# A change to a kernel

A Trainium2 kernel in raw Bass. Each change is traced through the code before it is run; then its result is given, and at the end why.

## The inputs

The reference program's inputs, by name, type and shape:

~~~text
x: float32 [64, 64, 256]
ctx_2048: float32 [64, 64, 256]
L0_attn_Wq: float32 [256, 2048]
L0_attn_Wk: float32 [256, 512]
L0_attn_Wv: float32 [256, 512]
L0_attn_Wo: float32 [2048, 256]
L0_xattn_wq: float32 [256, 2048]
L0_xattn_wk: float32 [256, 512]
L0_xattn_wv: float32 [256, 512]
L0_xattn_wo: float32 [2048, 256]
L0_xattn_wk_ctx: float32 [256, 512]
L0_xattn_wv_ctx: float32 [256, 512]
L0_xattn_q_norm_w: float32 [128]
L0_xattn_k_norm_w: float32 [128]
L0_ffn_w_gate: float32 [1024, 256]
L0_ffn_w_up: float32 [1024, 256]
L0_ffn_w_down: float32 [256, 1024]
L1_attn_q_weight: float32 [256, 256]
L1_attn_k_weight: float32 [256, 256]
L1_attn_v_weight: float32 [256, 256]
L1_attn_o_weight: float32 [256, 256]
L1_attn_q_bias: float32 [256]
L1_attn_k_bias: float32 [256]
L1_attn_v_bias: float32 [256]
L1_attn_o_bias: float32 [256]
L1_xattn_Wq: float32 [256, 256]
L1_xattn_Wk: float32 [64, 256]
L1_xattn_Wv: float32 [64, 256]
L1_xattn_Wfc: float32 [256, 256]
L1_xattn_bfc: float32 [256]
L1_ffn_input2: float32 [256, 256]
L1_ffn_scale: float32 []
L1_ffn_scale1: float32 []
~~~

## The kernel

This version passes the check below. Parts that the changes do not touch are left out, as marked.

~~~python
import concourse.bass as bass
from concourse import mybir
from contextlib import ExitStack
F32 = mybir.dt.float32
F32R = mybir.dt.float32r
BF16 = mybir.dt.bfloat16
FP8 = mybir.dt.float8e4
ALU = mybir.AluOpType
ACT = mybir.ActivationFunctionType
AX = mybir.AxisListType
D = 256
C = D // 128
S = 64
# ... lines 14 to 17 left out
def nth(turn, per_turn, k, unit=1):
    return turn * (per_turn * unit) + (k * unit + 1)
def hold(engine, passed):
    engine.sem_inc(passed, 1)
def product(pe, out, left, right, start, stop):
    pe.matmul(out, left[0], right[0], start=start, stop=False)
    pe.matmul(out, left[0], right[1], start=False, stop=False)
    return pe.matmul(out, left[1], right[0], start=False, stop=stop)
def parts(split):
    return split(0), split(1)
# ... lines 28 to 44 left out
class Shared:
    def __init__(self, nc, ctx, t, turns):
        self.nc, self.t, self.turns = nc, t, turns
        self.x = ctx.enter_context(nc.sbuf_tensor("sh_x", [128, NT, D], F32))
        self.bank = [ctx.enter_context(nc.psum_tensor(f"bank{b}", [128, 512], F32)) for b in range(8)]
        self.ident = ctx.enter_context(nc.sbuf_tensor("sh_ident", [128, 128], F32))
# ... lines 51 to 58 left out
def residual_stats(dve, sh, turn, n_tiles, y, y_ready, res_ready, stats_ready, meanvar_ready, norm_done):
    dve.wait_ge(norm_done, nth(turn, 1, 0))
    for r in range(n_tiles):
        dve.wait_ge(y_ready, nth(turn, n_tiles, r + 1))
        dve.tensor_tensor(sh.res[:, r:r + 1, :], y[r].rearrange("p (a n) -> p a n", a=1),
                          sh.x[:, bass.ds(turn * n_tiles + r, 1), :], ALU.add).then_inc(res_ready, 1)
    for r in range(n_tiles):
        dve.wait_ge(res_ready, nth(turn, n_tiles, r + 1))
        dve.bn_stats(sh.stats[:, r, :], sh.res[:, r, :]).then_inc(stats_ready, 1)
    for r in range(n_tiles):
        dve.wait_ge(stats_ready, nth(turn, n_tiles, r + 1))
        hold(dve, sh.passed_dve)
        dve.bn_aggr(sh.meanvar[:, r, :], sh.stats[:, r, :]).then_inc(meanvar_ready, 1)
def normalise(pool, sh, turn, n_tiles, meanvar_ready, norm_step, norm_done):
# ... lines 73 to 83 left out
    pool.tensor_tensor(sh.x[:, bass.ds(turn * n, n), :], sh.res[:, 0:n, :],
                       sh.shift[:, 0:n].unsqueeze(2).to_broadcast([128, n, D]), ALU.subtract).then_inc(norm_step, 1)
    pool.wait_ge(norm_step, nth(turn, 5, 5))
    pool.sem_inc(norm_done, 1)
def self_attention_block(nc, sh):
    t = sh.t
    H, G, HD = 16, 4, 128
    R = H // G
# ... lines 92 to 94 left out
    with ExitStack() as ctx:
        def sb(name, shape, dt=F32):
            return ctx.enter_context(nc.sbuf_tensor("a_" + name, shape, dt))
        def sem(name):
            s = nc.alloc_semaphore("a_" + name)
            looped.append(s)
            return s
# ... lines 102 to 108 left out
        xT = sb("xT", [128, 2, C, T2], F32R)
# ... lines 110 to 117 left out
        with nc.sbuf_tensor("a_stage", [128, 2, C * H * HD], F32) as stage:
# ... lines 119 to 125 left out
        bA, bS, bP, bO, bY = sh.bank[0:2], sh.bank[2], sh.bank[3], sh.bank[4:6], sh.bank[6:8]
# ... lines 127 to 138 left out
        x_high = sem("x_high")
        x_low = sem("x_low")
# ... lines 141 to 155 left out
        y_ready = sem("y_ready")
        res_ready, stats_ready, meanvar_ready = sem("res_ready"), sem("stats_ready"), sem("meanvar_ready")
        norm_step, norm_done = sem("norm_step"), sem("norm_done")
        block = ctx.enter_context(nc.Block())
        n_turns = sh.turns // 2
        @block.sync
        def _(sp):
# ... lines 163 to 165 left out
            sp.dma_start(xT_in[:, :, :], t["xT"][0]).then_inc(xT_loaded, 16)
            sp.dma_start(raw_q, t["L0_attn_Wq"].rearrange("(c p) n -> p c n", p=128)).then_inc(w_loaded[1], 16)
            sp.dma_start(cos[:, :], t["cosT"]).then_inc(tables_loaded, 16)
            sp.dma_start(sh.ident[:, :], t["ident"]).then_inc(tables_loaded, 16)
# ... lines 170 to 172 left out
            with sp.Fori(1, n_turns) as i:
                sp.wait_ge(x_low, nth(i - 1, 1, 1))
                sp.dma_start(xT_in[:, :, :], t["xT"][bass.ds(i, 1), :, :, :].rearrange("a p c n -> (a p) c n")).then_inc(xT_loaded, 16)
        @block.tensor
        def _(pe):
# ... lines 178 to 232 left out
            def project_out(i, g):
                pe.wait_ge(o_low, nth(i, 2 * G, 2 * g + 2))
                if g == 0:
                    pe.wait_ge(res_ready, nth(i, 2, 0))
                for r in range(2):
# ... lines 238 to 240 left out
                    if g == G - 1:
                        last.then_inc(y_ready, 1)
            def turn(now, before):
                if before is not None:
                    scores(before, 0)
                if now is not None:
                    pe.wait_ge(x_low, nth(now, 1, 1))
# ... lines 248 to 279 left out
        def _(dve):
            dve.wait_ge(tables_loaded, 32)
            for k, (folded, raw) in enumerate(((folded_k, raw_k), (folded_q, raw_q))):
                dve.wait_ge(w_loaded[k], 16)
                for c in range(C):
                    halves = raw[:, c, :].rearrange("p (h a e) -> p h a e", a=2, e=HD // 2)
                    out = folded[:, c, :].rearrange("p (h a e) -> p h a e", a=2, e=HD // 2)
                    dve.tensor_tensor(out[:, :, 0, :], halves[:, :, 0, :], halves[:, :, 1, :], ALU.subtract).then_inc(w_folded, 1)
# ... lines 288 to 291 left out
            def low_x(i):
                dve.wait_ge(x_high, nth(i, 1, 1))
                dve.tensor_tensor(xT[:, 1], xT_in[:, :, :], xT[:, 0].bitcast(F32), ALU.subtract).then_inc(x_low, 1)
# ... lines 295 to 310 left out
            def maximum(i, g):
# ... lines 312 to 315 left out
                dve.tensor_tensor(probs[:, g % 2, :].rearrange("p (a k) -> p a k", k=S), sc,
                                  mx[:, g % 2, :].unsqueeze(2).to_broadcast([128, 8, S]), ALU.subtract).then_inc(scores_used, 1)
# ... lines 318 to 323 left out
            def low_o(i, g):
                for b in range(2):
                    dve.wait_ge(o_taken, nth(i, 2 * G, 2 * g + b + 1))
                    dve.tensor_tensor(of_batch(1, g, b), bO[b][:, :].rearrange("p (r h q) -> p r h q", r=2, h=R),
                                      of_batch(0, g, b).bitcast(F32), ALU.subtract).then_inc(o_low, 1)
# ... lines 329 to 355 left out
        def _(act):
# ... lines 357 to 362 left out
            def high_x(i):
                act.wait_ge(xT_loaded, nth(i, 1, 1, 16))
                act.wait_ge(proj_ready, nth(i, 12, 0))
                act.copy(xT[:, 0], xT_in[:, :, :]).then_inc(x_high, 1)
            def take_v(i, r):
                act.wait_ge(proj_ready, nth(i, 12, 10 + r + 1))
                act.wait_ge(o_ready, nth(i, 2 * G, 0))
                act.copy(v[:, r, :], bA[r][:, :]).then_inc(proj_act, 1)
# ... lines 371 to 373 left out
            def take_pT(i, g):
                act.wait_ge(pT_ready, nth(i, G, g + 1))
                act.copy(pT[:, g % 2, :, :], bP[:, :].rearrange("p (r n) -> p r n", r=2)).then_inc(pT_taken, 1)
            def take_o(i, g):
                for b in range(2):
                    act.wait_ge(o_ready, nth(i, 2 * G, 2 * g + b + 1))
                    act.copy(of_batch(0, g, b), bO[b][:, :].rearrange("p (r h q) -> p r h q", r=2, h=R)).then_inc(o_taken, 1)
# ... lines 381 to 401 left out
        def _(pool):
# ... lines 403 to 406 left out
            with pool.Fori(0, n_turns) as i:
                for g in range(G):
                    pool.wait_ge(rs_ready, nth(i, G, g + 1))
                    pr = probs[:, g % 2, :].rearrange("p (a k) -> p a k", k=S)
                    pool.tensor_tensor(pr, pr, rs[:, g % 2, :].unsqueeze(2).to_broadcast([128, 8, S]), ALU.mult).then_inc(probs_ready, 1)
                normalise(pool, sh, i, 2, meanvar_ready, norm_step, norm_done)
def cross_attention_block(nc, sh):
    t = sh.t
    H, G, HD = 16, 4, 128
    R = H // G
# ... lines 417 to 422 left out
    with ExitStack() as ctx:
        looped = []
        def sb(name, shape, dt=F32):
            return ctx.enter_context(nc.sbuf_tensor("b_" + name, shape, dt))
        def sem(name):
            s = nc.alloc_semaphore("b_" + name)
            looped.append(s)
            return s
# ... lines 431 to 441 left out
        x_in = sb("x_in", [128, D])
        xT = sb("xT", [128, 2, C, 128], F32R)
# ... lines 444 to 447 left out
        with nc.sbuf_tensor("b_stage_q", [128, C, H * HD], F32) as stage:
# ... lines 449 to 462 left out
        with nc.sbuf_tensor("b_stage_o", [128, H, D], F32) as stage:
            full_o = stage[:, :, :]
        oT = sb("oT", [128, 2, H, 128], F32R)
        bA, bT, bS, bP, bO, bY = sh.bank[0:2], sh.bank[2:4], sh.bank[4], sh.bank[5], sh.bank[6], sh.bank[7]
# ... lines 467 to 475 left out
        x_low = sem("x_low")
        o_low = sem("o_low")
        x_in_ready = sem("x_in_ready")
# ... lines 479 to 489 left out
        turned = sem("turned")
# ... lines 491 to 502 left out
        y_ready = sem("y_ready")
        res_ready, stats_ready, meanvar_ready = sem("res_ready"), sem("stats_ready"), sem("meanvar_ready")
        norm_step, norm_done = sem("norm_step"), sem("norm_done")
# ... lines 506 to 514 left out
        def _(sp):
# ... lines 516 to 528 left out
            with sp.Fori(1, sh.turns) as i:
                sp.wait_ge(ctx_low, nth(i - 1, 1, 1))
                sp.dma_start(ctx_in[:, :, :], t["ctxT"][bass.ds(i, 1)].rearrange("a p c n -> (a p) c n")).then_inc(ctx_loaded, 16)
        @block.tensor
        def _(pe):
            pe.wait_ge(w_ready, len(pieces) - 1)
            pe.wait_ge(masks_ready, 2)
            def turn_x(i):
                pe.wait_ge(x_in_ready, nth(i, 1, 1))
# ... lines 538 to 540 left out
                last.then_inc(turned, 1)
# ... lines 542 to 549 left out
            def q_proj(i, g):
                project(i, Q + g, xT, wq[:, :, :, g * R * HD:(g + 1) * R * HD])
            def turn_unit(i, unit):
# ... lines 553 to 555 left out
                for h in range(R):
                    last = pe.transpose(bT[j % 2][:, h * 128:(h + 1) * 128], rows[:, unit, h * 128:(h + 1) * 128], sh.ident[:, :])
                last.then_inc(turned, 1)
# ... lines 559 to 568 left out
            def transpose_probs(i, g):
                pe.wait_ge(probs_ready, nth(i, G, g + 1))
                pe.wait_ge(pT_taken, nth(i, G, g))
                for j in range(4):
                    last = pe.transpose(bP[:, j * 128:(j + 1) * 128], probs[:, g % 2, j * 128:(j + 1) * 128], sh.ident[:, :])
# ... lines 574 to 582 left out
            def project_out(i, g):
                pe.wait_ge(o_low, nth(i, G, g + 1))
                if g == 0:
                    pe.wait_ge(res_ready, nth(i, 1, 0))
                for h in range(g * R, (g + 1) * R):
                    last = product(pe, bY[:, 0:D], parts(lambda a: oT[:, a, h, :]), parts(lambda a: wo[:, a, h, :]),
                                   start=(h == 0), stop=(h == H - 1))
                if g == G - 1:
                    last.then_inc(y_ready, 1)
            def turn(now, before):
                if before is not None:
                    scores(before, 0)
                if now is not None:
# ... lines 596 to 598 left out
                    pe.wait_ge(x_low, nth(now, 1, 1))
                    project(now, K, xT, wk)
# ... lines 601 to 611 left out
                if now is not None:
                    project(now, VC, ctxT, wvc)
                    project(now, V, xT, wv)
# ... lines 615 to 630 left out
            with pe.Fori(1, sh.turns) as i:
                turn(i, i - 1)
            turn(None, sh.turns - 1)
        @block.vector
        def _(dve):
# ... lines 636 to 638 left out
            for n in range(2):
                dve.tensor_tensor(rope_a[:, n, :], cos, norm_w[:, n, :], ALU.mult).then_inc(tables, 1)
                for a in range(2):
                    dve.tensor_tensor(rope_b[:, n, a * HALF:(a + 1) * HALF], sin[:, a * HALF:(a + 1) * HALF],
                                      norm_w[:, n, (1 - a) * HALF:(2 - a) * HALF], ALU.mult).then_inc(tables, 1)
            dve.wait_ge(tables, 6)
            def low_ctx(i):
                dve.wait_ge(ctx_high, nth(i, 1, 1))
                dve.tensor_tensor(ctxT[:, 1], ctx_in[:, :, :], ctxT[:, 0].bitcast(F32), ALU.subtract).then_inc(ctx_low, 1)
            def low_x(i):
                dve.wait_ge(turned_taken, nth(i, NU + 1, 1))
                dve.tensor_tensor(xT[:, 1], bT[0][:, 0:D].rearrange("p (c n) -> p c n", c=C), xT[:, 0].bitcast(F32),
                                  ALU.subtract).then_inc(x_low, 1)
            def low_o(i, g):
                dve.wait_ge(o_taken, nth(i, G, g + 1))
                heads = slice(g * R, (g + 1) * R)
                dve.tensor_tensor(oT[:, 1, heads].rearrange("p h (b q) -> p b h q", b=2),
                                  bO[:, :].rearrange("p (b h q) -> p b h q", b=2, h=R),
                                  oT[:, 0, heads].bitcast(F32).rearrange("p h (b q) -> p b h q", b=2), ALU.subtract).then_inc(o_low, 1)
            def rope(i, unit):
# ... lines 659 to 661 left out
                dve.wait_ge(turned, nth(i, NU + 1, 0))
                dve.wait_ge(normed, nth(i, NU, max(unit - 1, 0)))
                if unit == KC:
                    dve.tensor_tensor(slot.rearrange("p (h e) -> p h e", h=R), src.rearrange("p (h e) -> p h e", h=R),
                                      norm_w[:, 1, :].unsqueeze(1).to_broadcast([128, R, HD]), ALU.mult).then_inc(roped_part, 1)
                    return
                w = 1 if unit == K else 0
                dve.tensor_tensor(slot.rearrange("p (h e) -> p h e", h=R), src.rearrange("p (h e) -> p h e", h=R),
                                  rope_a[:, w, :].unsqueeze(1).to_broadcast([128, R, HD]), ALU.mult).then_inc(roped_part, 1)
                sw = swapped[:, unit % 2, :].rearrange("p (h a e) -> p h a e", a=2, e=HALF)
                sr = src.rearrange("p (h a e) -> p h a e", a=2, e=HALF)
                for a in range(2):
                    dve.tensor_tensor(sw[:, :, a, :], sr[:, :, 1 - a, :],
                                      rope_b[:, w, a * HALF:(a + 1) * HALF].unsqueeze(1).to_broadcast([128, R, HALF]),
                                      ALU.mult).then_inc(roped_part, 1)
# ... lines 677 to 683 left out
            def take_v(i, own):
                dve.wait_ge(proj_ready, nth(i, N_PROJ, VC + own + 1))
                dve.wait_ge(o_ready, nth(i, G, 0))
                for b in range(2):
                    last = dve.tensor_copy(v[own * S:(own + 1) * S, b, :], bA[(VC + own) % 2][b * S:(b + 1) * S, :])
                last.then_inc(v_taken, 1)
            def maximum(i, g):
# ... lines 691 to 694 left out
                dve.tensor_tensor(probs[:, g % 2, :].rearrange("p (a k) -> p a k", k=128), sc,
                                  mx[:, g % 2, :].unsqueeze(2).to_broadcast([128, R, 128]), ALU.subtract).then_inc(scores_used, 1)
# ... lines 697 to 702 left out
            def turn(now, before):
# ... lines 704 to 725 left out
                if before is not None:
                    residual_stats(dve, sh, before, 1, [bY[:, 0:D]], y_ready, res_ready, stats_ready, meanvar_ready, norm_done)
            turn(0, None)
            split_low(dve, pieces[-1], len(pieces) - 1, w_high, w_ready)
            with dve.Fori(1, sh.turns) as i:
                turn(i, i - 1)
            turn(None, sh.turns - 1)
        @block.scalar
        def _(act):
# ... lines 735 to 738 left out
            act.copy(causal[:, :], probs[:, 0, :]).then_inc(masks_ready, 1)
            act.copy(ident16[:, :], sh.ident[:, :]).then_inc(masks_ready, 1)
            def copy_x(i):
                act.wait_ge(turned, nth(i, NU + 1, 0))
                act.copy(x_in[:, :].rearrange("p (a n) -> p a n", a=1), sh.x[:, bass.ds(i, 1), :]).then_inc(x_in_ready, 1)
            def high_ctx(i):
                act.wait_ge(ctx_loaded, nth(i, 1, 1, 16))
                act.wait_ge(proj_ready, nth(i, N_PROJ, 0))
                act.copy(ctxT[:, 0], ctx_in[:, :, :]).then_inc(ctx_high, 1)
            def take_x(i):
                act.wait_ge(turned, nth(i, NU + 1, 1))
                act.wait_ge(proj_ready, nth(i, N_PROJ, 0))
                act.copy(xT[:, 0], bT[0][:, 0:D].rearrange("p (c n) -> p c n", c=C)).then_inc(turned_taken, 1)
            def square(i, unit):
                act.wait_ge(proj_ready, nth(i, N_PROJ, unit + 1))
                act.wait_ge(ss_ready, nth(i, NU, max(unit - 2, 0)))
                act.copy(raw[:, unit % 3, :], bA[unit % 2][:, :]).then_inc(proj_taken, 1)
# ... lines 756 to 758 left out
            def take_turned(i, unit):
                j = 1 + unit
                act.wait_ge(turned, nth(i, NU + 1, j + 1))
                act.wait_ge(scores_ready, nth(i, G, 0))
                src = bT[j % 2][:, :].rearrange("p (h b q) -> p h b q", h=R, b=2)
                if unit < Q:
                    last = act.copy(kT[:, :, :, unit, :], src)
                else:
                    last = act.copy(qT[:, unit - Q].rearrange("p b h q -> p h b q"), src)
# ... lines 768 to 771 left out
            def take_pT(i, g):
                act.wait_ge(pT_ready, nth(i, G, g + 1))
                act.copy(pT[:, g % 2].rearrange("p b (a h) q -> p a b (h q)", a=2),
                         bP[:, :].rearrange("p (a b n) -> p a b n", a=2, b=2)).then_inc(pT_taken, 1)
            def take_o(i, g):
                act.wait_ge(o_ready, nth(i, G, g + 1))
                act.copy(oT[:, 0, g * R:(g + 1) * R, :].rearrange("p h (b q) -> p b h q", b=2),
# ... lines 779 to 808 left out
            with act.Fori(1, sh.turns) as i:
                turn(i, i - 1)
            turn(None, sh.turns - 1)
        @block.gpsimd
        def _(pool):
            def norm(i, unit):
# ... lines 815 to 820 left out
                pool.tensor_scalar(rms[:, u, :], ss[:, u, :], 1.0 / HD, RMS_EPS, ALU.mult, ALU.add).then_inc(rms_step, 1)
# ... lines 822 to 827 left out
                pool.tensor_tensor(r, r, rms[:, u, :].unsqueeze(2).to_broadcast([128, R, HD]), ALU.mult).then_inc(normed, 1)
            def norm_probs(i, g):
                pool.wait_ge(rs_ready, nth(i, G, g + 1))
                pr = probs[:, g % 2, :].rearrange("p (a k) -> p a k", k=128)
                pool.tensor_tensor(pr, pr, rs[:, g % 2, :].unsqueeze(2).to_broadcast([128, R, 128]), ALU.mult).then_inc(probs_ready, 1)
            def turn(now, before):
                for n in range(NU):
                    if before is not None and n < G:
                        norm_probs(before, n)
                    if now is not None:
                        norm(now, n)
                if before is not None:
                    normalise(pool, sh, before, 1, meanvar_ready, norm_step, norm_done)
            turn(0, None)
            with pool.Fori(1, sh.turns) as i:
                turn(i, i - 1)
            turn(None, sh.turns - 1)
def gated_mlp_block(nc, sh):
    t = sh.t
    F = 1024
    J = F // 128
    with ExitStack() as ctx:
        looped = []
        def sb(name, shape, dt=F32):
            return ctx.enter_context(nc.sbuf_tensor("c_" + name, shape, dt))
        def sem(name):
            s = nc.alloc_semaphore("c_" + name)
            looped.append(s)
            return s
        full = [sb(name, [128, 2048]) for name in ("full_g", "full_u", "full_d")]
        wg = sb("wg", [128, 2, C, F], F32R)
        wu = sb("wu", [128, 2, C, F], F32R)
        wd = sb("wd", [128, 2, J, D], F32R)
# ... lines 861 to 878 stand in the diff
        h_low = sem("h_low")
# ... lines 880 to 886 stand in the diff
                turn(i, i + 1)
            turn(n_turns - 1, None)
        @block.sync
        def _(sp):
            for s in looped:
                sp.sem_inc(s, 1)
            for n, name in enumerate(("w_gateT", "w_upT", "w_downT")):
                sp.dma_start(pieces[n][2], t[name].rearrange("(c p) n -> p c n", p=128)).then_inc(w_loaded[n], 16)
        @block.tensor
# ... lines 896 to 923 stand in the diff
                for j in range(J - 2):
                    gate_up(cur, j + 2)
# ... lines 926 to 937 stand in the diff
            gate_up(0, 1)
            pe.wait_ge(w_ready, 3)
            turns_of(pe, turn)
# ... lines 941 to 952 stand in the diff
            def turn(cur, front):
                for j in range(1, J):
                    gated(cur, j)
                    low_h(cur, j - 1)
                if front is not None:
                    low_x(front)
# ... lines 959 to 965 stand in the diff
            gated(0, 0)
            turns_of(dve, turn)
# ... lines 968 to 983 stand in the diff
                    act.wait_ge(y_ready, nth(i, 2, 0))
                act.copy(hT[:, 0, j, :], h[:, j % 2, :]).then_inc(h_high, 1)
            def turn(cur, front):
                if front is not None:
                    copy_x(front)
                for j in range(1, J):
                    gate(cur, j)
                    high_h(cur, j - 1)
                if front is not None:
                    take_x(front)
                high_h(cur, J - 1)
                if front is not None:
                    gate(front, 0)
            copy_x(0)
            take_x(0)
            for n, piece in enumerate(pieces):
                act.wait_ge(w_loaded[n], 16)
                split_high(act, piece, w_high)
            gate(0, 0)
# ... lines 1003 to 1009 stand in the diff
    def __init__(self, nc, sb, sem, sh, name, count):
        self.sh, self.count = sh, count
        self.scaled, self.halved, self.squared = (sb(f"{name}_{k}", [128, 512]) for k in ("scaled", "halved", "squared"))
        self.clamped, self.clamped_half, self.mask, self.infinite = (
            sb(f"{name}_{k}", [128, 512]) for k in ("clamped", "clamped_half", "mask", "infinite"))
        self.small8, self.large8 = sb(name + "_small8", [128, 512], FP8), sb(name + "_large8", [128, 512], FP8)
        self.q = sb(name + "_q", [128, 512], BF16)
        self.scaled_ready = sem(name + "_scaled_ready")
        self.taken = sem(name + "_taken")
        self.step = sem(name + "_step")
        self.ready = sem(name + "_ready")
    def act(self, act, i, src, scale):
        act.activation(self.scaled[:, :], src, ACT.Copy, scale=scale).then_inc(self.scaled_ready, 1)
        act.wait_ge(self.scaled_ready, self.count(i, 3, 1))
        act.activation(self.halved[:, :], self.scaled[:, :], ACT.Copy, scale=0.5).then_inc(self.scaled_ready, 1)
        act.activation(self.squared[:, :], self.scaled[:, :], ACT.Square).then_inc(self.scaled_ready, 1)
    def dve(self, dve, i, q_free=None):
        top = self.LARGE
        if q_free:
            dve.wait_ge(self.ready, self.count(i, 1, 0))
        dve.wait_ge(self.scaled_ready, self.count(i, 3, 3))
        dve.tensor_scalar(self.infinite[:, :], self.squared[:, :], self.TOO_LARGE * self.TOO_LARGE, self.HUGE,
                          ALU.is_gt, ALU.mult).then_inc(self.taken, 1)
        dve.tensor_scalar(self.mask[:, :], self.squared[:, :], top * top, None, ALU.is_gt).then_inc(self.taken, 1)
        dve.tensor_scalar(self.clamped[:, :], self.scaled[:, :], top, -top, ALU.min, ALU.max).then_inc(self.taken, 1)
# ... lines 1035 to 1041 left out
        dve.scalar_tensor_tensor(out=self.mask[:, :], in0=self.infinite[:, :], scalar=self.HUGE, in1=self.mask[:, :],
                                 op0=ALU.mult, op1=ALU.add).then_inc(self.step, 1)
        dve.wait_ge(self.step, self.count(i, 5, 2))
        hold(dve, self.sh.passed_dve)
        dve.scalar_tensor_tensor(out=self.clamped[:, :], in0=self.large8[:, :], scalar=2.0, in1=self.small8[:, :],
                                 op0=ALU.mult, op1=ALU.subtract).then_inc(self.step, 1)
        dve.wait_ge(self.step, self.count(i, 5, 4))
        hold(dve, self.sh.passed_dve)
        dve.tensor_tensor(self.clamped[:, :], self.clamped[:, :], self.mask[:, :], ALU.mult).then_inc(self.step, 1)
# ... lines 1051 to 1054 left out
        dve.tensor_tensor(self.q[:, :], self.clamped[:, :], self.small8[:, :], ALU.add).then_inc(self.ready, 1)
def fp8_matmul_block(nc, sh):
    t = sh.t
    with ExitStack() as ctx:
        looped = []
        def sb(name, shape, dt=F32):
            return ctx.enter_context(nc.sbuf_tensor("f_" + name, shape, dt))
        def once(name):
            return nc.alloc_semaphore("f_" + name)
        def sem(name):
            s = once(name)
            looped.append(s)
            return s
# ... lines 1068 to 1071 left out
        x_in = sb("x_in", [128, 2, D])
# ... lines 1073 to 1075 left out
        bT, bY = sh.bank[0], sh.bank[6:8]
# ... lines 1077 to 1079 left out
        x_in_ready, turned = sem("x_in_ready"), sem("turned")
        y_ready = sem("y_ready")
        y_scaled = sem("y_scaled")
        res_ready, stats_ready, meanvar_ready = sem("res_ready"), sem("stats_ready"), sem("meanvar_ready")
        norm_step, norm_done = sem("norm_step"), sem("norm_done")
        n_turns = sh.turns // 2
        block = ctx.enter_context(nc.Block())
        def other_turns(engine, turn):
            with engine.Fori(0, n_turns - 1) as i:
                turn(i, i + 1)
            turn(n_turns - 1, None)
        @block.sync
        def _(sp):
# ... lines 1093 to 1097 left out
            with sp.Fori(0, n_turns) as i:
                sp.wait_ge(norm_done, nth(i, 1, 1))
                sp.dma_start(t["out"].rearrange("(n p) d -> p n d", p=128)[:, bass.ds(2 * i, 2), :],
                             sh.x[:, bass.ds(2 * i, 2), :]).then_inc(written, 16)
            sp.wait_ge(written, 16 * n_turns)
        @block.tensor
        def _(pe):
            def turn(cur, front):
                if front is not None:
                    pe.wait_ge(x_in_ready, nth(front, 1, 1))
                    pe.wait_ge(qx.scaled_ready, nth(front, 3, 0))
                    for r in range(2):
                        for c in range(C):
                            last = pe.transpose(bT[:, c * 256 + r * 128:c * 256 + (r + 1) * 128],
                                                x_in[:, r, c * 128:(c + 1) * 128], sh.ident[:, :])
                    last.then_inc(turned, 1)
                if cur is not None:
                    pe.wait_ge(qx.ready, nth(cur, 1, 1))
                    pe.wait_ge(y_scaled, nth(cur, 2, 0))
                    for r in range(2):
                        for c in range(C):
                            last = pe.matmul(bY[r][:, 0:D], qx.q[:, c * 256 + r * 128:c * 256 + (r + 1) * 128],
                                             qw.q[:, c * D:(c + 1) * D], start=(c == 0), stop=(c == C - 1))
                        last.then_inc(y_ready, 1)
            turn(None, 0)
            pe.wait_ge(qw.ready, 1)
            other_turns(pe, turn)
        @block.vector
        def _(dve):
            def turn(cur, front):
                if front is not None:
                    qx.dve(dve, front, (y_ready, nth(front, 2, 0)))
                if cur is not None:
                    residual_stats(dve, sh, cur, 2, [y_sb[:, r, :] for r in range(2)], y_scaled, res_ready, stats_ready, meanvar_ready, norm_done)
# ... lines 1132 to 1136 left out
            dve.tensor_tensor(unscale[:, :], inverse[:, 0:1], inverse[:, 1:2], ALU.mult).then_inc(unscale_step, 1)
            other_turns(dve, turn)
        @block.scalar
        def _(act):
            def turn(cur, front):
                if front is not None:
                    act.wait_ge(turned, nth(front, 1, 0))
                    act.copy(x_in[:, :, :], sh.x[:, bass.ds(front * 2, 2), :]).then_inc(x_in_ready, 1)
                    act.wait_ge(turned, nth(front, 1, 1))
                    act.wait_ge(qx.taken, nth(front, 4, 0))
                    qx.act(act, front, bT[:, :], scales[:, 0:1])
                if cur is not None:
                    act.wait_ge(res_ready, nth(cur, 2, 0))
                    for r in range(2):
                        act.wait_ge(y_ready, nth(cur, 2, r + 1))
                        act.activation(y_sb[:, r, :], bY[r][:, 0:D], ACT.Copy, scale=unscale[:, 0:1]).then_inc(y_scaled, 1)
# ... lines 1153 to 1159 left out
        def _(pool):
            with pool.Fori(0, n_turns) as i:
                normalise(pool, sh, i, 2, meanvar_ready, norm_step, norm_done)
# ... lines 1163 to 1168 left out
        if all(a is not None for a in args):
            step(*args)
    return maybe
class NarrowHeads:
# ... lines 1173 to 1177 left out
    def __init__(self, nc, sh, ctx, prefix, k_split):
        self.nc, self.sh, self.k_split = nc, sh, k_split
        self.looped = []
        def sb(name, shape, dt=F32):
            return ctx.enter_context(nc.sbuf_tensor(prefix + name, shape, dt))
        def sem(name):
            s = nc.alloc_semaphore(prefix + name)
            self.looped.append(s)
            return s
        self.sb, self.sem = sb, sem
        self.bA, self.bS, self.bP, self.bO, self.bX = sh.bank[0:2], sh.bank[2:4], sh.bank[4], sh.bank[5:7], sh.bank[7]
        self.x_in = sb("x_in", [128, 2, D])
# ... lines 1190 to 1205 left out
        self.x_in_ready = sem("x_in_ready")
# ... lines 1207 to 1225 left out
        self.y_ready = sem("y_ready")
        self.y_read = sem("y_read")
        self.res_ready, self.stats_ready, self.meanvar_ready = sem("res_ready"), sem("stats_ready"), sem("meanvar_ready")
        self.norm_step, self.norm_done = sem("norm_step"), sem("norm_done")
# ... lines 1230 to 1232 left out
    def take_selections(self, act):
        act.wait_ge(self.sel_loaded, 32)
        act.copy(self.sel_q[:, :, :].rearrange("p a n -> p (a n)"), self.sel_stage[:, 0]).then_inc(self.sel_ready, 1)
        act.copy(self.sel_k[:, :], self.sel_stage[:, 1]).then_inc(self.sel_ready, 1)
# ... lines 1237 to 1246 left out
    def turn_rows(self, pe, rows, turned):
        for r in range(2):
            for c in range(C):
                last = pe.transpose(self.bX[:, c * 256 + r * 128:c * 256 + (r + 1) * 128],
                                    rows[:, r, c * 128:(c + 1) * 128], self.sh.ident[:, :])
        last.then_inc(turned, 1)
    def stack_q(self, pe, i, u):
# ... lines 1254 to 1256 left out
        for gg in range(2):
            g = 2 * u + gg
            o = self.bA[n % 2][:, gg * 256:(gg + 1) * 256]
# ... lines 1260 to 1263 left out
    def stack_k(self, pe, i, u):
# ... lines 1265 to 1268 left out
        for gg in range(2):
            g = 2 * u + gg
            o = self.bA[n % 2][:, gg * 256:(gg + 1) * 256]
# ... lines 1272 to 1285 left out
    def turn_probs(self, pe, i, s):
        pe.wait_ge(self.exp_ready, nth(i, self.UNITS, s + 1))
        pe.wait_ge(self.pT_taken, nth(i, self.UNITS, s))
        for j in range(4):
            last = pe.transpose(self.bP[:, j * 128:(j + 1) * 128], self.probs[:, s % 4, j * 128:(j + 1) * 128], self.sh.ident[:, :])
# ... lines 1291 to 1300 left out
    def turn_pe(self, pe, cur, back, front, after, context_ready, project_qk, project_v, project_out):
        S, PT, PV = (of_turn(lambda i, s, f=f: f(pe, i, s)) for f in (self.scores, self.turn_probs, self.weigh))
# ... lines 1303 to 1321 left out
        if back is not None:
            pe.wait_ge(self.ctx_taken, nth(back, 1, 1))
            project_out(back).then_inc(self.y_ready, 1)
# ... lines 1325 to 1336 left out
    def turn_x(self, pe, i, cur, back):
        pe.wait_ge(self.x_in_ready, nth(i, 1, 1))
# ... lines 1339 to 1344 left out
    def softmax_start(self, dve, i, s):
# ... lines 1346 to 1349 left out
        dve.tensor_tensor(self.probs[:, s % 4, :].rearrange("p (a k) -> p a k", k=S), sc,
                          self.mx[:, s % 2, :].unsqueeze(2).to_broadcast([128, 8, S]), ALU.subtract).then_inc(self.scores_used, 1)
# ... lines 1352 to 1375 left out
    def take_k_stack(self, engine, i, u, heads, taken):
# ... lines 1377 to 1381 left out
        for h in heads:
            p = slice(32 * h, 32 * h + 32)
            copy = engine.copy if engine is self.nc.scalar else engine.tensor_copy
# ... lines 1385 to 1389 left out
    def take_pT(self, act, i, s):
        act.wait_ge(self.pT_ready, nth(i, self.UNITS, s + 1))
        act.copy(self.pT[:, s % 2, :, :], self.bP[:, :].rearrange("p (j n) -> p j n", j=4)).then_inc(self.pT_taken, 1)
# ... lines 1393 to 1407 left out
    def copy_x(self, act, i):
        act.wait_ge(self.x_turned, nth(i, 1, 0))
        act.copy(self.x_in[:, :, :], self.sh.x[:, bass.ds(i * 2, 2), :]).then_inc(self.x_in_ready, 1)
    def take_turned(self, act, i, turned, dst, taken):
        act.wait_ge(turned, nth(i, 1, 1))
        act.copy(dst[:, :, :], self.bX[:, :].rearrange("p (c n) -> p c n", c=C)).then_inc(taken, 1)
# ... lines 1414 to 1442 left out
def low_part(dve, lo, full, hi, sem):
    dve.tensor_tensor(lo, full, hi.bitcast(F32), ALU.subtract).then_inc(sem, 1)
def add_y_bias(dve, att, i, y_sb, bias):
    dve.wait_ge(att.y_ready, nth(i, 1, 1))
    dve.wait_ge(att.res_ready, nth(i, 2, 0))
# ... lines 1448 to 1452 left out
def grouped_cross_attention_block(nc, sh):
    t = sh.t
    with ExitStack() as ctx:
        att = NarrowHeads(nc, sh, ctx, "e_", lambda g: [(att.sel_k[:, g * 128:(g + 1) * 128], k_split[:, :])])
        sb, sem = att.sb, att.sem
# ... lines 1458 to 1462 left out
        xT = sb("xT", [128, C, 256])
# ... lines 1464 to 1475 left out
        n_turns = sh.turns // 2
        @block.sync
        def _(sp):
# ... lines 1479 to 1484 left out
            with sp.Fori(0, n_turns) as i:
                sp.wait_ge(att.v_ready, nth(i, 1, 0))
                for r in range(2):
                    sp.dma_start(cT[:, :, r * 128:(r + 1) * 128],
                                 t["ctxT"][bass.ds(2 * i + r, 1)].rearrange("a p c n -> (a p) c n")).then_inc(c_loaded, 16)
# ... lines 1490 to 1544 left out
        def _(act):
            att.take_selections(act)
            def take_projections(i):
                act.wait_ge(att.a_ready, nth(i, att.N_A, 1))
                act.wait_ge(att.q_split, nth(i, 2, 0))
                act.copy(k_full[:, :], att.bA[0][0:64, 0:256]).then_inc(full_ready, 1)
                act.copy(k_hi[:, :], att.bA[0][0:64, 0:256]).then_inc(hi_ready, 1)
                act.wait_ge(full_ready, nth(i, 2, 1))
                act.wait_ge(hi_ready, nth(i, 3, 1))
                act.copy(k_split[0:64, :], k_hi[:, :].bitcast(F32)).then_inc(hi_ready, 1)
                act.sem_inc(att.a_taken, 1)
                act.wait_ge(att.a_ready, nth(i, att.N_A, 2))
                act.copy(q_full[:, :, :], att.bA[1][:, :].rearrange("p (c n) -> p c n", c=C)).then_inc(full_ready, 1)
                act.wait_ge(full_ready, nth(i, 2, 2))
                act.sem_inc(att.a_taken, 1)
                act.copy(att.q_hi[:, :, :], q_full[:, :, :]).then_inc(hi_ready, 1)
            def take_ctx(i):
                act.wait_ge(att.y_ready, nth(i, 1, 0))
# ... lines 1563 to 1574 left out
class ChunkQuantiser:
    M = 8
    STEPS = 17
    def __init__(self, att, prefix):
        sb, sem = att.sb, att.sem
# ... lines 1580 to 1592 left out
        self.ready = sem(prefix + "ready")
# ... lines 1594 to 1618 left out
    def scale_and_round(self, dve, i, powers, rounded, free):
# ... lines 1620 to 1656 left out
        dve.tensor_tensor(self.result[:, :, :].rearrange("p c (m r) -> p (c m) r", r=CHUNK),
                          c.rearrange("p c (m r) -> p (c m) r", r=CHUNK),
                          self.scale[:, :].unsqueeze(2).to_broadcast([128, C * self.M, CHUNK]), ALU.mult).then_inc(self.ready, 1)
    def pool(self, pool, i):
        pool.wait_ge(self.step, nth(i, self.STEPS, 8))
        hold(pool, self.passed)
        pool.partition_all_reduce(self.tmax_all[:, :], self.tmax[:, :], 128, bass.bass_isa.ReduceOp.max).then_inc(self.tmax_ready, 1)
        pool.tensor_copy(self.spread[:, :, :].rearrange("p c (m r) -> p (c m) r", r=CHUNK),
                         self.bias[:, :].unsqueeze(2).to_broadcast([128, C * self.M, CHUNK])).then_inc(self.spread_ready, 1)
def quantised_attention_block(nc, sh):
    t = sh.t
    with ExitStack() as ctx:
# ... lines 1669 to 1671 left out
        sb, sem = att.sb, att.sem
# ... lines 1673 to 1681 left out
        xT = sb("xT", [128, C, 256])
# ... lines 1683 to 1698 left out
        n_turns = sh.turns // 2
# ... lines 1700 to 1715 left out
        def _(pe):
# ... lines 1717 to 1747 left out
            def project_qk(i):
                pe.wait_ge(qx.spread_ready, nth(i, 1, 1))
                pe.wait_ge(qx.ready, nth(i, 1, 1))
# ... lines 1751 to 1755 left out
            def project_out(i):
                pe.wait_ge(qc.spread_ready, nth(i, 1, 1))
                pe.wait_ge(qc.ready, nth(i, 1, 1))
# ... lines 1759 to 1763 left out
        def _(dve):
# ... lines 1765 to 1771 left out
            dve.tensor_scalar(w_max[:, :], w_max[:, :], 1.0 / Q_MAX, 1e-9, ALU.mult, ALU.max).then_inc(w_step, 1)
# ... lines 1773 to 1775 left out
            dve.tensor_tensor(ints, rows, spread(w_inv[:, :]), ALU.mult).then_inc(w_step, 1)
# ... lines 1777 to 1779 left out
            dve.tensor_tensor(ints, ints, spread(w_max[:, :]), ALU.mult).then_inc(w_step, 1)
# ... lines 1781 to 1864 left out
def program(nc, t, turns=NT):
    with ExitStack() as ctx:
        sh = Shared(nc, ctx, t, turns)
# ... lines 1868 to 1928 left out
~~~

## The check

Each version is built for the chip and then run in the instruction-level simulator with its race detector on. The run must end, and the outputs must be finite and agree with the reference within bounds. A version can fail by a data race, a semaphore race, a deadlock, NaN or inf, wrong values, a read of memory that it has not written, or a refusal by the build. The simulator fills memory that was never written with NaN and refuses most reads of bytes that still belong to an earlier tile.

## Change 1, to the kernel above

~~~diff
--- before.py
+++ after.py
@@ -861,18 +861,21 @@
         pieces = (to_split(wg, full[0][:, :].rearrange("p (c n) -> p c n", c=C), 1)
                   + to_split(wu, full[1][:, :].rearrange("p (c n) -> p c n", c=C), 1)
                   + to_split(wd, full[2][:, :].rearrange("p (j n) -> p j n", j=J), 1))
-        x_in = sb("x_in", [128, 2, D])
-        xT = sb("xT", [128, 2, C, 256], F32R)
-        silu = sb("silu", [128, 2, 256])
-        h = sb("h", [128, 2, 256])
-        hT = sb("hT", [128, 2, J, 256], F32R)
-        bA, bT, bY = sh.bank[0:3], sh.bank[3], sh.bank[6:8]
+        N = 512
+        NR = N // 128
+        x_in = sb("x_in", [128, NR, D])
+        xT = sb("xT", [128, 2, C, N], F32R)
+        silu = sb("silu", [128, 2, N])
+        h = sb("h", [128, 2, N])
+        hT = sb("hT", [128, 2, J, N], F32R)
+        bG, bU, bT = sh.bank[0:2], sh.bank[2:4], sh.bank[4:6]
+        bY = [sh.bank[6 + r // 2][:, r % 2 * D:(r % 2 + 1) * D] for r in range(NR)]
         w_loaded = [nc.alloc_semaphore(f"c_w_loaded{n}") for n in range(3)]
         w_high = nc.alloc_semaphore("c_w_high")
         w_ready = nc.alloc_semaphore("c_w_ready")
         x_in_ready, turned = sem("x_in_ready"), sem("turned")
         x_high, x_low = sem("x_high"), sem("x_low")
-        gu_ready = sem("gu_ready")
+        g_ready, u_ready = sem("g_ready"), sem("u_ready")
         silu_ready = sem("silu_ready")
         h_ready = sem("h_ready")
         h_high = sem("h_high")
@@ -880,7 +883,7 @@
         y_ready = sem("y_ready")
         res_ready, stats_ready, meanvar_ready = sem("res_ready"), sem("stats_ready"), sem("meanvar_ready")
         norm_step, norm_done = sem("norm_step"), sem("norm_done")
-        n_turns = sh.turns // 2
+        n_turns = sh.turns // NR
         block = ctx.enter_context(nc.Block())
         def turns_of(engine, turn):
             with engine.Fori(0, n_turns - 1) as i:
@@ -896,28 +899,27 @@
         def _(pe):
             def turn_x(i):
                 pe.wait_ge(x_in_ready, nth(i, 1, 1))
-                pe.wait_ge(x_low, nth(i, 1, 0))
-                for r in range(2):
+                pe.wait_ge(x_low, nth(i, C, 0))
+                for c in range(C):
+                    for r in range(NR):
+                        last = pe.transpose(bT[c][:, r * 128:(r + 1) * 128], x_in[:, r, c * 128:(c + 1) * 128], sh.ident[:, :])
+                    last.then_inc(turned, 1)
+            def gate_up(i, j):
+                pe.wait_ge(h_ready, nth(i, J, max(j - 1, 0)))
+                if j == 0:
+                    pe.wait_ge(x_low, nth(i, C, C))
+                for w, bank, ready in ((wg, bG, g_ready), (wu, bU, u_ready)):
                     for c in range(C):
-                        last = pe.transpose(bT[:, c * 256 + r * 128:c * 256 + (r + 1) * 128],
-                                            x_in[:, r, c * 128:(c + 1) * 128], sh.ident[:, :])
-                last.then_inc(turned, 1)
-            def gate_up(i, j):
-                pe.wait_ge(h_ready, nth(i, J, max(j - 2, 0)))
-                if j == 0:
-                    pe.wait_ge(x_low, nth(i, 1, 1))
-                for k, w in ((0, wg), (1, wu)):
-                    for c in range(C):
-                        last = product(pe, bA[j % 3][:, k * 256:(k + 1) * 256], parts(lambda a: w[:, a, c, j * 128:(j + 1) * 128]),
+                        last = product(pe, bank[j % 2][:, :], parts(lambda a: w[:, a, c, j * 128:(j + 1) * 128]),
                                        parts(lambda a: xT[:, a, c, :]), start=(c == 0), stop=(c == C - 1))
-                last.then_inc(gu_ready, 1)
+                    last.then_inc(ready, 1)
             def down(i, j):
                 pe.wait_ge(h_low, nth(i, J, j + 1))
                 if j == 0:
-                    pe.wait_ge(res_ready, nth(i, 2, 0))
-                for r in range(2):
-                    last = product(pe, bY[r][:, 0:D], parts(lambda a: hT[:, a, j, r * 128:(r + 1) * 128]), parts(lambda a: wd[:, a, j, :]),
-                                   start=(j == 0), stop=(j == J - 1))
+                    pe.wait_ge(res_ready, nth(i, NR, 0))
+                for r in range(NR):
+                    last = product(pe, bY[r], parts(lambda a: hT[:, a, j, r * 128:(r + 1) * 128]), parts(lambda a: wd[:, a, j, :]),
+                                   start=(j == 0 and r % 2 == 0), stop=(j == J - 1 and r % 2 == 1))
                     if j == J - 1:
                         last.then_inc(y_ready, 1)
             def turn(cur, front):
@@ -926,12 +928,12 @@
                     down(cur, j)
                     if j == 2 and front is not None:
                         turn_x(front)
+                if front is not None:
+                    gate_up(front, 0)
                 down(cur, J - 2)
                 if front is not None:
-                    gate_up(front, 0)
+                    gate_up(front, 1)
                 down(cur, J - 1)
-                if front is not None:
-                    gate_up(front, 1)
             turn_x(0)
             pe.wait_ge(w_ready, 2)
             gate_up(0, 0)
@@ -941,12 +943,14 @@
         @block.vector
         def _(dve):
             def low_x(i):
-                dve.wait_ge(x_high, nth(i, 1, 1))
-                dve.tensor_tensor(xT[:, 1], bT[:, :].rearrange("p (c n) -> p c n", c=C), xT[:, 0].bitcast(F32), ALU.subtract).then_inc(x_low, 1)
+                for c in range(C):
+                    dve.wait_ge(x_high, nth(i, C, c + 1))
+                    dve.tensor_tensor(xT[:, 1, c], bT[c][:, :], xT[:, 0, c].bitcast(F32), ALU.subtract).then_inc(x_low, 1)
             def gated(i, j):
                 dve.wait_ge(silu_ready, nth(i, J, j + 1))
+                dve.wait_ge(u_ready, nth(i, J, j + 1))
                 dve.wait_ge(h_low, nth(i, J, max(j - 1, 0)))
-                dve.tensor_tensor(h[:, j % 2, :], silu[:, j % 2, :], bA[j % 3][:, 256:512], ALU.mult).then_inc(h_ready, 1)
+                dve.tensor_tensor(h[:, j % 2, :], silu[:, j % 2, :], bU[j % 2][:, :], ALU.mult).then_inc(h_ready, 1)
             def low_h(i, j):
                 dve.wait_ge(h_high, nth(i, J, j + 1))
                 dve.tensor_tensor(hT[:, 1, j, :], h[:, j % 2, :], hT[:, 0, j, :].bitcast(F32), ALU.subtract).then_inc(h_low, 1)
@@ -959,7 +963,8 @@
                 low_h(cur, J - 1)
                 if front is not None:
                     gated(front, 0)
-                residual_stats(dve, sh, cur, 2, [b[:, 0:D] for b in bY], y_ready, res_ready, stats_ready, meanvar_ready, norm_done)
+                for k in range(NR // 2):
+                    residual_stats(dve, sh, cur * (NR // 2) + k, 2, bY[2 * k:2 * k + 2], y_ready, res_ready, stats_ready, meanvar_ready, norm_done)
             low_x(0)
             for n, piece in enumerate(pieces):
                 split_low(dve, piece, n, w_high, w_ready)
@@ -968,16 +973,17 @@
         @block.scalar
         def _(act):
             def copy_x(i):
-                act.wait_ge(turned, nth(i, 1, 0))
-                act.copy(x_in[:, :, :], sh.x[:, bass.ds(i * 2, 2), :]).then_inc(x_in_ready, 1)
+                act.wait_ge(turned, nth(i, C, 0))
+                act.copy(x_in[:, :, :], sh.x[:, bass.ds(i * NR, NR), :]).then_inc(x_in_ready, 1)
             def take_x(i):
-                act.wait_ge(turned, nth(i, 1, 1))
-                act.wait_ge(gu_ready, nth(i, J, 0))
-                act.copy(xT[:, 0], bT[:, :].rearrange("p (c n) -> p c n", c=C)).then_inc(x_high, 1)
+                act.wait_ge(u_ready, nth(i, J, 0))
+                for c in range(C):
+                    act.wait_ge(turned, nth(i, C, c + 1))
+                    act.copy(xT[:, 0, c], bT[c][:, :]).then_inc(x_high, 1)
             def gate(i, j):
-                act.wait_ge(gu_ready, nth(i, J, j + 1))
+                act.wait_ge(g_ready, nth(i, J, j + 1))
                 act.wait_ge(h_ready, nth(i, J, max(j - 1, 0)))
-                act.activation(silu[:, j % 2, :], bA[j % 3][:, 0:256], ACT.Silu).then_inc(silu_ready, 1)
+                act.activation(silu[:, j % 2, :], bG[j % 2][:, :], ACT.Silu).then_inc(silu_ready, 1)
             def high_h(i, j):
                 act.wait_ge(h_ready, nth(i, J, j + 1))
                 if j == 0:
@@ -1003,7 +1009,7 @@
             turns_of(act, turn)
         @block.gpsimd
         def _(pool):
-            with pool.Fori(0, n_turns) as i:
+            with pool.Fori(0, n_turns * NR // 2) as i:
                 normalise(pool, sh, i, 2, meanvar_ready, norm_step, norm_done)
 class Fp8Quantiser:
     LARGE, TOO_LARGE, HUGE = 240.0, 464.0, 3e38
~~~

### Trace

1. The hunks in order.
 - Buffers: `N = 512`, `NR = 4`. `x_in`, `xT`, `silu`, `h` and `hT` double. `bG` = banks 0-1, `bU` = 2-3, `bT` = 4-5. `bY` becomes four 256-column halves of banks 6 and 7. `gu_ready` splits into `g_ready` and `u_ready`; `n_turns = sh.turns // NR`.
 - PE: `turn_x` fills one bank per `c` with `turned` +1 each. `gate_up` uses depth 2. `down` has four outputs with new start and stop flags. The order at the end of `turn` moves.
 - DVE: `low_x` runs per `c`, `gated` also waits `u_ready`, and `residual_stats` runs twice per turn.
 - ACT: `copy_x` and `take_x` get new counts, and `gate` waits for `g_ready`.
 - GpSimd: trip count `n_turns * NR // 2`.

2. Space. The growth per partition is `x_in` 2, `xT` 4, `silu` 2, `h` 2 and `hT` 16 KiB, 26 in all. The block's printed buffers come to 24 + 48 + 4 + 8 + 4 + 4 + 32 = 124 KiB. `sh.x` takes NT KiB and NT is on a left-out line, so no total can be formed. Nothing printed points at an overflow. A gate or up output is 512 fp32 = 2 KiB, exactly one bank.

3. `turn_x`, `take_x`, `low_x`. Every looped semaphore starts at 1.
 - For i=0, `x_low` ≥ 1 passes. Four transposes fill bank 4 and `turned` becomes 2, then bank 5 and 3. ACT waits `nth(0, 2, c + 1)` = 2, 3. DVE waits `x_high` 2, 3.
 - Can PE be writing bank 5 while ACT reads bank 4? Those are different banks. For i=1 PE waits `x_low` ≥ 3, so both DVE reads have finished, and each followed its ACT read through `x_high`.
 - `copy_x(1)` waits `turned` ≥ 3, so all transposes have read `x_in`.
 - `take_x(1)` waits `u_ready` ≥ 9, so every earlier use of `xT` is over. This chain holds.

4. `gate_up` at depth 2. `gate_up(i, j)` waits `h_ready` at `nth(i, J, max(j - 1, 0))`.
 - For j=2 that is count 1, so `gated(i, 0)` is done. It had waited `silu_ready`, so the ACT read of `bG[0]` is done too.
 - For j=7 it waits on six products, so slot 1 was freed by j=5.
 - For j=0 or 1 of the next turn, `8i + 1` covers all of the last turn.
 - `gate` needs `g_ready`, and `gated` needs `silu_ready` and `u_ready`. Both wait for the bank's last matmul.

5. Does the moved `gate_up(front, 0)` ahead of `down(cur, 6)` make a cycle? It needs eight `h_ready` of `cur` and both `x_low` of `front`.
 - `gated(cur, 7)` needs `gate_up(cur, 7)`, which PE issued at j=5, and `h_low` of six.
 - DVE then does `low_h(cur, 6)`, which needs `high_h(cur, 6)`. ACT issues that before `take_x(front)`.
 - `take_x(front)` needs `turned`, which PE produced at j=2, and the eight `u_ready`. Nothing there needs `down(cur, 6)`, so no cycle appears.
 - `gate_up(front, 1)` asks for the same eight products and passes.

6. The wait in `high_h` remains `act.wait_ge(y_ready, nth(i, 2, 0))`, while `y_ready` now rises four times a turn. At i=2 it asks 5, where the end of turn 1 would be 9. Is `hT` overwritten early?
 - `high_h(2, 0)` also waits `h_ready` of (2, 0), which needs `gate_up(2, 0)`. PE issues that after `down(1, 5)`, and the PE page states that matmuls complete in program order. Slice 0 was read by `down(1, 0)`.
 - Slice 6 needs `gate_up(2, 6)` and slice 7 needs `gate_up(2, 7)`. Both come after `down(1, 7)`.
 - The wait is too weak on its own, but the `h_ready` chain orders these writes.

7. The accumulation flags of `bY`. With j=0, r=0 has `start` true and r=1 has it false in the same bank. The Trainium skill's PSUM page says a `first_mm` matmul clears the written bits of the whole bank over the quadrants it writes, and that a later matmul without it overwrites where bits are clear. So columns 256-511 are overwritten by r=1's first matmul and added to afterwards. r=2 and r=3 do the same in bank 7. The values are right so far. `stop` is true only for odd r, so r=0's half is signalled before the pair's last matmul.

8. Counts of `residual_stats`. The turn argument is `2 * cur + k`. `y_ready` is awaited at `2(2cur + k) + r + 2`: 2, 3, 4, 5 for cur=0. The `sh.x` tile is `2(2cur + k) + r`, 0 to 3. GpSimd runs `sh.turns // 2` trips and matches one `norm_done` per call. PE waits `res_ready` at `4i + 1`, so the next `down(i, 0)` finds all four halves read. The counts are right.

9. Can DVE read bank 6 while PE writes it? In `down(0, 7)` PE issues three matmuls into bank 6 columns 0-255, then `last.then_inc(y_ready, 1)`, giving 2. Next come three matmuls for r=1 into `bY[1]`, which is bank 6 columns 256-511.
 - DVE has finished `low_h(0, 7)`, since `down(0, 7)` waited for it. `gated(1, 0)` depends on `gate_up(1, 0)`, issued before `down(0, 6)`, and on ACT work that does not wait for r=1.
 - DVE then meets `dve.wait_ge(y_ready, nth(turn, n_tiles, r + 1))` with turn 0 and r=0, which asks 2. `norm_done` ≥ 1 holds from the start.
 - So `dve.tensor_tensor(sh.res[:, r:r + 1, :], y[r]...)` may read bank 6, all 128 partitions, while the r=1 matmuls write that bank on the same partitions. No printed wait separates them; `y_ready` = 3 would.
 - The same holds for r=2 against r=3 in bank 7, reached when `k=1` comes early enough. That call waits for `norm_done` of k=0, so in practice it is later.

10. Does the disjoint column range save it? The PSUM page says a TensorE write and a VectorE read of one bank and quadrant collide even at disjoint columns, and that the hardware raises an error and does not arbitrate. In the old code r=0 and r=1 had banks 6 and 7 separately, so the early read was harmless. The halves now share a bank and the early signal stays.

11. Forecast. The fault met first is the unordered PE write and DVE read of bank 6 at the end of the first turn. Three matmuls follow the increment, so the overlap is likely in time and is unordered in any case. The weak `y_ready` wait of step 6 is covered by other waits, and no deadlock or wrong count was found. A PSUM bank conflict should be reported.

Verdict before the run: it fails with a data race (chance of passing: 8 in 100).

### Result

The version failed with a data race.

~~~text
PsumBankConflict: PSUM bank conflict (core 0): DVE READ(bank6) and the earlier PE WRITE(bank6) both use PSUM bank 6, partitions 0-31, and nothing orders them: the earlier instruction is PE instruction #10210 and engine DVE is only synchronized with PE instructions through #10207.
Prior Instruction I-3174 :  PE Matmult out=[dt.float32@bank6_set+256:[[512, 128], [1, 256]]] in=[dt.float32r@c_wd_set+1792:[[4096, 128], [1, 256]], dt.float32r@c_hT_set+7808:[[8192, 128], [1, 128]]] start_tensor_calc=False stop_tensor_calc=True tile_size=(128, 128) tile_position=(0, 0)  update:S[c_y_ready]++1
Current Instruction I-3483 : DVE TensorTensor out=[dt.float32@sh_res_set:[[512, 128], [1, 256]]] in=[dt.float32@bank6_set:[[512, 128], [1, 256]], dt.float32@sh_x_set:R[DVE_tmp_3488][[8192, 128], [1, 256]]] op=AluOpType.add  update:S[c_res_ready]++1
~~~

## Trying a fix

Step 9 found this fault: DVE's `sh.res` add reads bank 6 synchronized only through PE #10207, r=0's signal, while #10210, r=1's last matmul, writes `bank6_set+256`. Each pair's reads, bank 7 included, need the odd half's `y_ready` first; a wait in this block spares the shared `residual_stats`.

~~~diff
--- before.py
+++ after.py
@@ -965,4 +965,5 @@
                     gated(front, 0)
                 for k in range(NR // 2):
+                    dve.wait_ge(y_ready, nth(cur, NR, 2 * k + 2))
                     residual_stats(dve, sh, cur * (NR // 2) + k, 2, bY[2 * k:2 * k + 2], y_ready, res_ready, stats_ready, meanvar_ready, norm_done)
             low_x(0)
~~~

For `cur` = 0 the new waits ask 3 and 5, the counts after r=1 and r=3, so both halves of a bank are written before DVE reads either. PE reaches those increments without the residual adds of the same turn, so no cycle should arise. The later increments follow the counted ones on PE. What remains is a fault hidden behind this one; the short `high_h` count still rests on step 6's chain. Chance of passing: 85 in 100.

The patched version passed the check.

The run confirms that the ordering closes the reported bank 6 conflict; the patched version was not run on a chip. The patch cures the fault and keeps the shared banks and `N = 512`. It gives up reading one half while the other is still being written. The bank 7 wait was not tested alone. In `high_h`, `nth(i, 2, 0)` still assumes two increments a turn and could be mended too.

## Why change 1 failed

The rule comes from the PSUM page of the Trainium skill: two engines may not touch one bank and quadrant unordered, even at different columns. Before the change, r=0 and r=1 wrote separate banks, which made the early increment harmless. The fault can show on a chip too: that page measures a collision error and mostly wrong reads when such accesses overlap.

The trace in hindsight. Step 9 decided it, with step 10 supplying the bank rule. The last sentence of step 7 gives a wrong reason: the early signal does not follow from `stop`, but from `last.then_inc(y_ready, 1)`, which runs for every r at j = 7. The result settles step 9's "may" about bank 6. The pair r=2 and r=3 in bank 7 was not reported; its delay through `norm_done` "in practice" is a guess about timing, since that wait does not order r=3's matmuls. The patched version orders that pair as well. The weak wait `nth(i, 2, 0)` in `high_h`, step 6, remains there, covered by the `h_ready` chain.

To carry over. When a change packs two outputs into one PSUM bank on the same partitions, check that each read is ordered, before or after, against every write that another engine makes to that bank and quadrant, and not only against the writes to the reader's own columns.
